# A change to a kernel

A Trainium2 kernel in raw Bass. Each change is traced through the code before it is run; then its result is given, and at the end why.

## The inputs

From the reference program:

~~~python
kernel_name = 'mk_adj_preln_d2_adj_r2_510ff8'
_drawn_inputs = setup_inputs
def setup_inputs(seed: int=0):
    np.random.seed(seed)
    _w = jnp.asarray
    def _rec_inputs():
        import jax
        import jax.numpy as jnp
        _gk = jax.random.key(seed)
        x = -0.000929 + 1 * jax.random.normal(jax.random.fold_in(_gk, 1), (4096, 128), jnp.float32)
        _a = jax.random.bernoulli(jax.random.fold_in(_gk, 2), 0.00390625, (4096, 4096))
        _a = jnp.logical_or(_a, jnp.eye(4096, dtype=bool))
        _af = _a.astype(jnp.float32)
        _af = _af * jax.random.uniform(jax.random.fold_in(_gk, 3), (4096, 4096), jnp.float32, 0.05, 1)
        adj = _af
        return (x, adj)
    x, adj = _rec_inputs()
    def _L0_gnn_setup():
        import jax, jax.numpy as jnp
        import numpy as np
        N = 4096
        H = 128
        key = jax.random.key(seed)
        k_x, k_A, k_W = jax.random.split(key, 3)
        x = jax.random.normal(k_x, (N, H), dtype=jnp.float32)
        A = jax.random.uniform(k_A, (N, N), dtype=jnp.float32)
        alpha = jnp.array([0.5], dtype=jnp.float32)
        bound = 1.0 / np.sqrt(H)
        W = jax.random.uniform(k_W, (H, H), dtype=jnp.float32, minval=-bound, maxval=bound)
        b = jnp.zeros((H,), dtype=jnp.float32)
        t = jnp.zeros((1,), dtype=jnp.float32)
        return {'t': t, 'x': x, 'A': A, 'alpha': alpha, 'W': W, 'b': b}
    _L0_gnn_all = _L0_gnn_setup()
    _L0_gnn_in = {k: v for k, v in _L0_gnn_all.items() if k in ('t', 'alpha', 'W', 'b')}
    del _L0_gnn_all
    def _L1_gnn_setup():
        import jax, jax.numpy as jnp
        import numpy as np
        def _lap_mul(A, x):
            d = 1.0 / jnp.sqrt(jnp.sum(A, axis=-1))
            return d[:, None] * (A @ (d[:, None] * x))
        key = jax.random.key(seed)
        k1, k2, k3, k4, k5, k6 = jax.random.split(key, 6)
        N, D_IN, D_OUT = (2048, 128, 128)
        x = jax.random.normal(k1, (N, D_IN), dtype=jnp.float32)
        A = jax.random.uniform(k2, (N, N), dtype=jnp.float32)
        s1 = 1.0 / np.sqrt(D_IN)
        W1 = jax.random.uniform(k3, (D_IN, D_OUT), minval=-s1, maxval=s1, dtype=jnp.float32)
        b1 = jax.random.uniform(k4, (D_OUT,), minval=-s1, maxval=s1, dtype=jnp.float32)
        W2 = jax.random.uniform(k5, (D_IN, D_OUT), minval=-s1, maxval=s1, dtype=jnp.float32)
        b2 = jax.random.uniform(k6, (D_OUT,), minval=-s1, maxval=s1, dtype=jnp.float32)
        return {'x': x, 'A': A, 'W1': W1, 'b1': b1, 'W2': W2, 'b2': b2, 'sigma': 1, 'k': 4}
    _L1_gnn_all = _L1_gnn_setup()
    _L1_gnn_in = {k: v for k, v in _L1_gnn_all.items() if k in ('W1', 'b1', 'W2', 'b2')}
    del _L1_gnn_all
    return {'x': x, 'adj': adj, 'L0_gnn_t': _L0_gnn_in['t'], 'L0_gnn_alpha': _L0_gnn_in['alpha'], 'L0_gnn_W': _L0_gnn_in['W'], 'L0_gnn_b': _L0_gnn_in['b'], 'L1_gnn_W1': _L1_gnn_in['W1'], 'L1_gnn_b1': _L1_gnn_in['b1'], 'L1_gnn_W2': _L1_gnn_in['W2'], 'L1_gnn_b2': _L1_gnn_in['b2']}
def setup_inputs(seed=0):
    import zlib
    import numpy as np
    out = dict(_drawn_inputs(seed))
    spreads = {'L0_gnn_b': (0.0, 0.1)}
    factors = {'L1_gnn_b1': 2.767}
    for name, (base, spread) in spreads.items():
        noise = np.random.default_rng([zlib.crc32(name.encode()), seed]).standard_normal(out[name].shape)
        drawn = base * np.exp(spread * noise) if base else spread * noise
        out[name] = jnp.asarray(drawn.astype(out[name].dtype))
    for name, factor in factors.items():
        out[name] = (out[name] * factor).astype(out[name].dtype)
    return out
~~~

## The kernel

This version passes the check below. Parts that the changes do not touch are left out, as marked.

~~~python
from contextlib import ExitStack
import concourse.bass as bass
from concourse import mybir
F32 = mybir.dt.float32
F32R = mybir.dt.float32r
U32 = mybir.dt.uint32
ALU = mybir.AluOpType
ACT = mybir.ActivationFunctionType
AX = mybir.AxisListType
P = 128
CHUNK = 512
K = CHUNK // P
SLOTS = 4
NEAR = 4
ROW_SLOTS = 3
TOP = 8
LN_EPS = 1e-5
SIM_EPS = 1e-10
LEAK = 0.1
DMA = 16
def graph_layers(nc, x_d, at_d, alpha_d, wt_d, b_d, w1_d, b1_d, w2_d, b2_d, ident_d, out_d, u_d):
    N, H = x_d.shape
    TILES = N // P
    CHUNKS = N // CHUNK
    GROUPS = TILES // K
    LAPS = GROUPS // SLOTS
    SWEEP = CHUNKS * GROUPS
    PAIRS = CHUNKS // 2
    assert H == P and CHUNKS % 2 == 0 and GROUPS == LAPS * SLOTS and PAIRS * 2 == 8
    x_tiles = x_d.rearrange("(t p) f -> p t f", p=P)
    out_tiles = out_d.rearrange("(t p) f -> p t f", p=P)
    u_tiles = u_d.rearrange("(t p) f -> p t f", p=P)
    with ExitStack() as ctx:
        def sb(name, shape, dt=F32):
            return ctx.enter_context(nc.sbuf_tensor(name, shape, dt))
        def sem(name):
            return ctx.enter_context(nc.semaphore(name))
# ... lines 38 to 75 left out
        feat_now = sb("feat_now", [P, K, P])
# ... lines 77 to 86 left out
        KB = 1024
        arena = sb("arena", [P, 112 * KB // 4])
        arena_at = nc.sbuf_base - 112 * KB
        def region(name, offset, shape, dt=F32):
            return nc.alloc_sbuf_tensor_at(name, shape, dt, offset=arena_at + offset * KB)
        h_t = region("h_t", 32, [P, N])
        acc = region("acc", 48, [P, K, CHUNK])
        feat_a = region("feat_a", 64, [P, TILES, P])
        feat_b = [region(f"feat_b_{x}", o, [P, TILES, P], F32R) for x, o in (("hi", 0), ("lo", 16))]
        a_parts2 = [region(f"a2_{x}", o, [P, 2, K, CHUNK], F32R) for x, o in (("hi", 80), ("lo", 96))]
        z_hi = region("z_hi", 32, [P, N], F32R)
        z_lo = region("z_lo", 48, [P, N], F32R)
        z_norm = region("z_norm", 64, [P, N], F32R)
        rows = region("rows", 0, [P, 2, N])
        feat_c = [region(f"feat_c_{x}", o, [P, TILES, P], F32R) for x, o in (("hi", 80), ("lo", 96))]
        a_parts3 = [region(f"a3_{x}", o, [P, 2, K, CHUNK], F32R) for x, o in (("hi", 0), ("lo", 16))]
        gathered = [region(f"gathered{s}", o, [P, K * NEAR, P]) for s, o in enumerate((32, 40, 72))]
        y_all = region("y_all", 48, [P, N])
        near_sum = region("near_sum", 64, [P, K, P])
        out_sb = region("out_sb", 66, [P, ROW_SLOTS, K, P])
        psum = ctx.enter_context(nc.psum_tensor("psum", [P, 8, CHUNK], F32))
        BANK_W, BANK_DEG, BANK_T, BANK_Q = 2, 3, 4, 5
        BANK_PAIRS = 4
        ps_w = psum[:, BANK_W, :].rearrange("p (k f) -> p k f", k=K)
        ps_deg = psum[:, BANK_DEG, 0:K]
        ps_t = psum[:, BANK_T, :]
        ps_q = psum[:, BANK_Q, :]
        x_in = sem("x_in")
        small_in = [sem(f"small_in{i}") for i in range(8)]
        load_done = [sem(f"load_done{s}") for s in range(SLOTS)]
        pe_groups = sem("pe_groups")
        dve_groups = sem("dve_groups")
        hi_ready = sem("hi_ready")
        tile_in = [sem(f"tile_in{k}") for k in range(K)]
        tile_used = sem("tile_used")
        unread = sem("unread")
        consts = sem("consts")
        var_ready = sem("var_ready")
        rstd_ready = sem("rstd_ready")
        h_norm = sem("h_norm")
        h_ready = sem("h_ready")
        ht_psum = sem("ht_psum")
        ht_ready = sem("ht_ready")
        y1_ready = sem("y1_ready")
        y_ready = sem("y_ready")
        y_kept = sem("y_kept")
        near_psum = sem("near_psum")
        y3_ready = sem("y3_ready")
# ... lines 135 to 149 left out
        z_staged = sem("z_staged")
        pair_ready = sem("pair_ready")
        pair_free = sem("pair_free")
        row_ready = sem("row_ready")
# ... lines 154 to 158 left out
        feat_ready = sem("feat_ready")
        feat_c_ready = sem("feat_c_ready")
        u_stored = sem("u_stored")
        rows_in = [[sem(f"rows_in{s}_{k}") for k in range(K)] for s in range(ROW_SLOTS)]
        idx_ready = sem("idx_ready")
        rows_scaled = sem("rows_scaled")
        near_ready = sem("near_ready")
        b2_added = sem("b2_added")
        stored = [sem(f"stored{s}") for s in range(ROW_SLOTS)]
        def free_at_first(eng, *whats):
            for what in whats:
                eng.sem_inc(what, 1)
        EARLY = 3
        at_tiles = at_d.rearrange("c g p (k n) -> g k p c n", k=K)
        def tiles(t, c):
            return t[:, bass.ds(c * K, K)] if not isinstance(c, int) else t[:, c * K:(c + 1) * K]
        def tile_at(t, i):
            return t[:, bass.ds(i, 1)] if not isinstance(i, int) else t[:, i:i + 1]
        def cols(t, c):
            return t[:, bass.ds(c * CHUNK, CHUNK)] if not isinstance(c, int) else t[:, c * CHUNK:(c + 1) * CHUNK]
        def over_features(v):
            return v.unsqueeze(2).to_broadcast([P, K, P])
        def over_tiles(v):
            return v.unsqueeze(1).to_broadcast([P, K, P])
        def wait_apart(eng, what, value):
            eng.wait_ge(what, value)
            eng.sem_inc(unread, 1)
        def tiles_of(d, c):
            return tiles(d, c)
        def early_tile(k):
            return ring[:, SLOTS // 2 + k % 2, 0:EARLY, :]
        def arrived(eng, sweep, c, g):
            before = sweep * CHUNKS * LAPS - (EARLY * LAPS if sweep == 2 else 0)
            eng.wait_ge(load_done[g % SLOTS], (c * LAPS + (g // SLOTS + 1 + before)) * DMA)
        def split_count(sweep, c, g):
            return c * GROUPS + (g + 1 + ((sweep - 1) * SWEEP - (EARLY * GROUPS if sweep == 2 else 0)))
        block = ctx.enter_context(nc.Block())
        @block.sync
        def _(sp):
            for g in range(GROUPS):
                sp.dma_start(x_sb[:, g * K:(g + 1) * K, :], x_tiles[:, g * K:(g + 1) * K, :]).then_inc(x_in, DMA)
            def load(sweep, c, g):
                n = c * GROUPS + g + (sweep * SWEEP - (EARLY * GROUPS if sweep == 2 else 0))
                if sweep == 0 and (not isinstance(n, int) or n >= SLOTS):
                    sp.wait_ge(pe_groups, n - SLOTS + 1)
                if sweep == 1 and isinstance(n, int) and n - SLOTS < SWEEP:
                    sp.wait_ge(pe_groups, n - SLOTS + 1)
                if not isinstance(n, int) or n >= SLOTS:
                    sp.wait_ge(dve_groups, n - SLOTS + 1)
                sp.dma_start(ring[:, g % SLOTS].rearrange("p k n -> p (k n)"),
                             at_d[c, g]).then_inc(load_done[g % SLOTS], DMA)
            for sweep in range(2):
                for g in range(GROUPS):
                    load(sweep, 0, g)
                with sp.Fori(1, CHUNKS) as c:
                    for g in range(GROUPS):
                        load(sweep, c, g)
            def load_tiles(i, first):
                for k in range(K):
                    if not first or k >= 2:
                        sp.wait_ge(tile_used, i * K + k - 1)
                    sp.dma_start(early_tile(k), at_tiles[i, k][:, 0:EARLY, :]).then_inc(tile_in[k], DMA)
            sp.wait_ge(dve_groups, 2 * SWEEP)
            load_tiles(0, True)
            with sp.Fori(1, GROUPS) as i:
                load_tiles(i, False)
            for g in range(GROUPS):
                if g % SLOTS == SLOTS // 2 and g < SLOTS:
                    sp.wait_ge(tile_used, TILES)
                load(2, EARLY, g)
            with sp.Fori(EARLY + 1, CHUNKS) as c:
                for g in range(GROUPS):
                    load(2, c, g)
        @block.tensor
        def _(pe):
            def transposes(g):
                pe.wait_ge(h_ready, g + 1)
                if g >= 2:
                    pe.wait_ge(ht_ready, g - 1)
                for k in range(K):
                    last = nc.tensor.transpose(psum[:, BANK_T + g % 2, k * P:(k + 1) * P], feat_a[:, g * K + k, :], ident[:, :])
                last.then_inc(ht_psum, 1)
            def stream(sweep, c, par, feat, between):
                first = isinstance(c, int) and c == 0
                for g in range(GROUPS):
                    if sweep == 0 and first:
                        transposes(g)
                    arrived(pe, sweep, c, g)
                    for k in range(K):
                        t = g * K + k
                        last = nc.tensor.matmul(psum[:, par, :], feat[:, t, :], ring[:, g % SLOTS, k, :],
                                                start=(t == 0), stop=(t == TILES - 1))
                    last.then_inc(pe_groups, 1)
                    if between is not None:
                        between(g)
            def stream_parts(sweep, c, par, feat, a_parts, between):
                for g in range(GROUPS):
                    if sweep == 1 and isinstance(c, int) and c == 0:
                        pe.wait_ge(feat_b_ready, g + 2)
                    if sweep == 2 and g == 0:
                        pe.wait_ge(y_kept, c - 1)
                    if sweep == 2 and isinstance(c, int) and c == EARLY:
                        pe.wait_ge(feat_c_ready, g + 1)
                    pe.wait_ge(hi_ready, split_count(sweep, c, g))
                    for k in range(K):
                        for m in range(2):
                            nc.tensor.matmul(psum[:, par, :], feat[m][:, g * K + k, :], a_parts[0][:, g % 2, k, :],
                                             start=(g == k == m == 0), stop=False)
                    pe.wait_ge(dve_groups, split_count(sweep, c, g) + SWEEP)
                    for k in range(K):
                        last = nc.tensor.matmul(psum[:, par, :], feat[0][:, g * K + k, :], a_parts[1][:, g % 2, k, :],
                                                start=False, stop=(g == GROUPS - 1 and k == K - 1))
                    last.then_inc(pe_groups, 1)
                    if between is not None:
                        between(g)
            def weights(n, rhs):
                pe.wait_ge(w_used, n + 1)
                for k in range(K):
                    last = nc.tensor.matmul(ps_w[:, k, :], prod_t[:, k * P:(k + 1) * P], rhs[:, :], start=True, stop=True)
                return last
            def finish1(c, g):
                if g == 1:
                    pe.wait_ge(y1_ready, c + 1)
                    weights(c, wt)
                    for k in range(K):
                        last = nc.tensor.matmul(ps_deg[:, k:k + 1], deg_part[:, k * P:(k + 1) * P], ones[:, 0:1], start=True, stop=True)
                    last.then_inc(w_ready, 1)
            def finish2(c, g):
# ... lines 287 to 295 left out
                if g == 5:
                    pe.wait_ge(zt_split, c + 1)
                    pe.wait_ge(q_done, c + 1)
                    nc.tensor.matmul(ps_q, ones[:, :], z_sq_t[:, :], start=True, stop=True).then_inc(q_psum, 1)
            def turn_near(c):
                pe.wait_ge(near_ready, c + (ROW_SLOTS + 1))
                pe.wait_ge(y3_ready, c + 1)
                for k in range(K):
                    last = nc.tensor.transpose(ps_t[:, k * P:(k + 1) * P], near_sum[:, k, :], ident[:, :])
                last.then_inc(near_psum, 1)
            def weigh3(c):
                pe.wait_ge(y3_ready, c + 2)
                weights(c + 2 * CHUNKS, w2).then_inc(w_ready, 1)
            def even3(i, g):
                if g == 1:
                    weigh3(i * 3 - 6)
                if g == 4:
                    turn_near(i * 3 - 5)
                if g == 6:
                    weigh3(i * 3 - 5)
            def odd3(i, g):
                if g == 0:
                    turn_near(i * 3 - 4)
                if g == 2:
                    weigh3(i * 3 - 4)
                if g == 6:
                    turn_near(i * 3 - 3)
            free_at_first(pe, zt_psum, q_psum, near_psum)
            def run_sweep(stream, before, finish):
                stream(0, 0, before)
                with pe.Fori(0, CHUNKS // 2 - 1) as i:
                    for j in range(1, 3):
                        stream(i * 2 + j, j % 2, lambda g, c=i * 2 + j: finish(c, g))
                stream(CHUNKS - 1, 1, lambda g: finish(CHUNKS - 1, g))
            for i in range(1, 8):
                pe.wait_ge(small_in[i], DMA)
            pe.wait_ge(consts, 1)
            run_sweep(lambda c, par, b: stream(0, c, par, feat_a, b), None, lambda c, g: finish1(c - 1, g))
            run_sweep(lambda c, par, b: stream_parts(1, c, par, feat_b, a_parts2, b),
                      lambda g: finish1(CHUNKS - 1, g), lambda c, g: finish2(c - 1, g))
            for g in range(GROUPS):
                finish2(CHUNKS - 1, g)
            pe.wait_ge(z_done, CHUNKS + 1)
            pe.wait_ge(q_done, CHUNKS + 1)
            pe.wait_ge(w_used, 2 * CHUNKS + 1)
            for b in range(EARLY):
                nc.tensor.matmul(psum[:, b, :], zeros[:, 0:P], zeros[:, :], start=True, stop=False, skip_group_check=True)
            def early(i, k):
                pe.wait_ge(feat_ready, i + 1)
                pe.wait_ge(tile_in[k], (i + 1) * DMA)
                for b in range(EARLY):
                    last = nc.tensor.matmul(psum[:, b, :], feat_now[:, k, :], early_tile(k)[:, b, :],
                                            start=False, stop=False, skip_group_check=True)
                last.then_inc(tile_used, 1)
            def distances(i, lag):
                for k in range(K):
                    pe.wait_ge(z_staged, i * K + (k + 1))
                    for q in range(PAIRS):
                        pe.wait_ge(pair_free, (i * K + k) * PAIRS + (q + 1))
                        parts = ((pick[:, :], z_norm), (z_hi_now[:, k, :], z_hi), (z_hi_now[:, k, :], z_lo),
                                 (z_lo_now[:, k, :], z_hi))
                        for m, (lhs, rhs) in enumerate(parts):
                            for b in range(2):
                                last = nc.tensor.matmul(psum[:, BANK_PAIRS + 2 * (q % 2) + b, :], lhs, cols(rhs, 2 * q + b),
                                                        start=(m == 0), stop=(m == len(parts) - 1))
                        last.then_inc(pair_ready, 1)
                    if lag:
                        early(i - 2, k)
            for i in range(2):
                distances(i, False)
            with pe.Fori(2, GROUPS) as i:
                distances(i, True)
            for i in range(GROUPS - 2, GROUPS):
                for k in range(K):
                    early(i, k)
            pe.wait_ge(pair_free, TILES * PAIRS + 2)
            pe.wait_ge(y_kept, EARLY)
            stream_parts(2, EARLY, 1, feat_c, a_parts3, None)
            turn_near(0)
            with pe.Fori(2, CHUNKS // 2) as i:
                stream_parts(2, i * 2, 0, feat_c, a_parts3, lambda g: even3(i, g))
                stream_parts(2, i * 2 + 1, 1, feat_c, a_parts3, lambda g: odd3(i, g))
            weigh3(CHUNKS - 2)
            turn_near(CHUNKS - 1)
            weigh3(CHUNKS - 1)
        @block.scalar
        def _(act):
            for i, (to, of) in enumerate(((alpha, alpha_d), (ident, ident_d), (wt, wt_d), (w1, w1_d), (w2, w2_d),
                                          (b_row, b_d), (b1_row, b1_d), (b2_row, b2_d))):
                act.dma_start(to[:, :], of).then_inc(small_in[i], DMA)
            free_at_first(act, h1_ready, sq_ready)
            for slot in range(ROW_SLOTS):
                act.sem_inc(stored[slot], DMA)
            def h_of(g):
                act.wait_ge(h_norm, g + 1)
                nc.scalar.activation(feat_a[:, g * K:(g + 1) * K, :], h1[:, g * K:(g + 1) * K, :], ACT.Relu).then_inc(h_ready, 1)
            def ht_of(g):
                act.wait_ge(ht_psum, g + 1)
                nc.scalar.activation(cols(h_t, g), psum[:, BANK_T + g % 2, :], ACT.Copy, scale=beta[:, 0:1]).then_inc(ht_ready, 1)
            for g in range(GROUPS):
                h_of(g)
# ... lines 397 to 399 left out
            def features(c):
                act.wait_ge(norm_ready, c + 1)
                nc.scalar.activation(tiles(h1, c), norm[:, :, :], ACT.Relu)
                nc.scalar.activation(tiles(d_col, c), pow_out[:, 1, :], ACT.Copy)
                act.wait_ge(feat_b_ready, c + 1)
                for k in range(K):
                    nc.scalar.activation(feat_now[:, k, :], norm[:, k, :], ACT.Relu, scale=pow_out[:, 1, k:k + 1])
                act.drain()
                nc.scalar.activation(tiles(feat_b[0], c), feat_now[:, :, :], ACT.Copy).then_inc(h1_ready, 1)
            with act.Fori(0, CHUNKS - 1) as c:
                features(c)
            def upper(sweep, c, g, a_parts):
                act.wait_ge(pe_groups, split_count(sweep, c, g) + (SWEEP - 2))
                arrived(act, sweep, c, g)
                nc.scalar.activation(a_parts[0][:, g % 2], ring[:, g % SLOTS], ACT.Copy).then_inc(hi_ready, 1)
            def finish2(c, par, g):
                if g == 1:
                    act.wait_ge(pe_groups, c * GROUPS + (SWEEP + GROUPS))
                    act.wait_ge(w_ready, c + CHUNKS)
                    nc.scalar.activation(prod_t[:, :], psum[:, par, :], ACT.Copy).then_inc(y_ready, 1)
                if g == 4:
                    act.drain()
# ... lines 422 to 431 left out
                if g == 7:
                    act.wait_ge(q_psum, c + 2)
                    nc.scalar.activation(cols(z_norm, c), ps_q, ACT.Copy, scale=-0.5).then_inc(q_split, 1)
            def chunk2(c, before, par):
                for g in range(GROUPS):
                    upper(1, c, g, a_parts2)
                    if before is not None:
                        finish2(before, par, g)
                    elif g == 4:
                        features(CHUNKS - 1)
# ... lines 442 to 451 left out
            def similarities(i, last):
                act.wait_ge(dist_ready, i + 1)
                nc.scalar.activation(tiles(sim, i), dist[:, :, :], ACT.Exp, scale=-0.5).then_inc(sim_ready, 1)
            def rows_of(i, before):
                for k in range(K):
                    act.wait_ge(row_free, i * K + (k + 1))
                    for half_row in range(2):
                        for q in range(half_row * PAIRS // 2, (half_row + 1) * PAIRS // 2):
                            wait_apart(act, pair_ready, (i * K + k) * PAIRS + (q + 1))
                            nc.scalar.activation(rows[:, k % 2, q * 2 * CHUNK:(q + 1) * 2 * CHUNK],
                                                 psum[:, BANK_PAIRS + 2 * (q % 2):BANK_PAIRS + 2 * (q % 2) + 2, :].rearrange("p b n -> p (b n)"),
                                                 ACT.Relu, scale=-2.0, bias=tile_at(sq_col, i * K + k)).then_inc(pair_free, 1)
                        act.drain()
                        part = rows[:, k % 2, half_row * N // 2:(half_row + 1) * N // 2]
                        last = nc.scalar.activation(part, part, ACT.Copy, scale=-1.0)
                    last.then_inc(row_ready, 1)
                    if k == 1 and before:
                        similarities(i - 1, False)
            rows_of(0, False)
            with act.Fori(1, GROUPS) as i:
                rows_of(i, True)
            similarities(GROUPS - 1, True)
            def keep(c, par):
                nc.scalar.activation(cols(y_all, c), psum[:, par, :], ACT.Copy).then_inc(y_kept, 1)
            def store_out(c, slot):
                act.wait_ge(w_used, c + (2 * CHUNKS + 2))
                act.dma_start(tiles_of(out_tiles, c), out_sb[:, slot]).then_inc(stored[slot], DMA)
            def scale_rows(c, slot, uses, k):
                if isinstance(uses, int):
                    act.wait_ge(rows_in[slot][k], (uses + 1) * NEAR * DMA)
                else:
                    wait_apart(act, rows_in[slot][k], (uses + 1) * (NEAR * DMA))
                for j in range(NEAR):
                    row = gathered[slot][:, k * NEAR + j, :]
                    last = nc.scalar.activation(row, row, ACT.Copy, scale=tile_at(sim, c * K + k)[:, 0, j:j + 1])
                last.then_inc(rows_scaled, 1)
            def scale_rows_with(g, at, c, slot, uses):
                for k in range(K):
                    if g == min(at - 2 + k, at):
                        scale_rows(c, slot, uses, k)
            act.wait_ge(tile_used, TILES)
            act.wait_ge(row_free, TILES + 2)
            for b in range(EARLY):
                keep(b, b)
            for g in range(GROUPS):
                upper(2, EARLY, g, a_parts3)
                scale_rows_with(g, GROUPS - 1, 0, 0, 0)
            def keep_with(g, c, par):
                if g == 1:
                    act.wait_ge(pe_groups, split_count(2, c, GROUPS - 1) + SWEEP)
                    keep(c, par)
            with act.Fori(2, CHUNKS // 2) as i:
                for g in range(GROUPS):
                    upper(2, i * 2, g, a_parts3)
                    keep_with(g, i * 2 - 1, 1)
                    scale_rows_with(g, 2, i * 3 - 5, 1, i - 2)
                    scale_rows_with(g, 6, i * 3 - 4, 2, i - 2)
                    if g == 4:
                        store_out(i * 3 - 6, 0)
                for g in range(GROUPS):
                    upper(2, i * 2 + 1, g, a_parts3)
                    keep_with(g, i * 2, 0)
                    scale_rows_with(g, 4, i * 3 - 3, 0, i - 1)
                    if g == 1:
                        store_out(i * 3 - 5, 1)
                    if g == 5:
                        store_out(i * 3 - 4, 2)
            act.wait_ge(pe_groups, split_count(2, CHUNKS - 1, GROUPS - 1) + SWEEP)
            keep(CHUNKS - 1, 1)
            store_out(CHUNKS - 2, 0)
            for k in range(K):
                scale_rows(CHUNKS - 1, 1, (CHUNKS - 1) // ROW_SLOTS, k)
            store_out(CHUNKS - 1, 1)
            for slot in range(ROW_SLOTS):
                act.wait_ge(stored[slot], (len(range(slot, CHUNKS, ROW_SLOTS)) + 1) * DMA)
        @block.vector
        def _(dve):
            free_at_first(dve, w_used, z_done, q_done, y3_ready, feat_b_ready)
            dve.wait_ge(x_in, GROUPS * DMA)
            for t in range(TILES):
                nc.vector.bn_stats(stats[:, t, :], x_sb[:, t, :])
            dve.drain()
            for t in range(TILES):
                nc.vector.bn_aggr(mean_var[:, t, :], stats[:, t, :])
            dve.drain()
            nc.vector.tensor_scalar(var_eps[:, :], mean_var[:, :, 1], LN_EPS, None, ALU.add).then_inc(var_ready, 1)
            dve.wait_ge(small_in[0], DMA)
            nc.vector.tensor_scalar(beta[:, :], alpha[:, :], -1.0, 1.0, ALU.mult, ALU.add)
            dve.wait_ge(rstd_ready, 1)
            for t in range(TILES):
                last = nc.vector.tensor_scalar(h1[:, t, :], x_sb[:, t, :], mean_var[:, t, 0:1], rstd0[:, t:t + 1],
                                               ALU.subtract, ALU.mult)
                if t % K == K - 1:
                    last.then_inc(h_norm, 1)
            def row_sums(c, g):
                dve.drain()
                arrived(dve, 0, c, g)
                a = acc[:, :, :].rearrange("p k n -> p (k n)")
                r = ring[:, g % SLOTS].rearrange("p k n -> p (k n)")
                if g == 0:
                    nc.vector.tensor_copy(a, r).then_inc(dve_groups, 1)
                else:
                    nc.vector.tensor_tensor(a, a, r, ALU.add).then_inc(dve_groups, 1)
            def fold_sums():
                dve.drain()
                nc.vector.tensor_tensor(acc[:, 0:2, :], acc[:, 0:2, :], acc[:, 2:4, :], ALU.add)
                dve.drain()
                nc.vector.tensor_tensor(deg_part[:, :], acc[:, 0, :], acc[:, 1, :], ALU.add)
            def mix(c, par):
                dve.wait_ge(pe_groups, (c + 1) * GROUPS)
                nc.vector.scalar_tensor_tensor(out=prod_t[:, :], in0=psum[:, par, :], scalar=alpha[:, 0:1], in1=cols(h_t, c),
                                               op0=ALU.mult, op1=ALU.add).then_inc(y1_ready, 1)
            def finish1_a(c):
# ... lines 565 to 591 left out
                dve.wait_ge(h1_ready, c + 1)
                nc.vector.tensor_scalar(pow_in[:, 0, :], mean_var[:, 0:K, 1], LN_EPS, None, ALU.add).then_inc(pow_wanted, 1)
            def finish1_b(c):
                dve.wait_ge(pow_ready, c + 1)
                for k in range(K):
                    last = nc.vector.tensor_scalar(norm[:, k, :], tile_at(x_sb, c * K + k)[:, 0], mean_var[:, k, 0:1],
                                                   pow_out[:, 0, k:k + 1], ALU.subtract, ALU.mult)
                last.then_inc(norm_ready, 1)
            def finish1_c(c):
                dve.wait_ge(h1_ready, c + 2)
                nc.vector.tensor_tensor(tiles(feat_b[1], c), feat_now[:, :, :], tiles(feat_b[0], c).bitcast(F32),
                                        ALU.subtract).then_inc(feat_b_ready, 1)
            dve.wait_ge(small_in[5], DMA)
            def sums_of(c, before, par=None):
                if before is not None:
                    mix(before, par)
                for g in range(GROUPS):
                    row_sums(c, g)
                    if before is not None and g == 1:
                        finish1_a(before)
                    if before is not None and g == 2:
                        finish1_b(before)
                    if before is not None and g == 4:
                        finish1_c(before)
                fold_sums()
# ... lines 617 to 622 left out
            mix(CHUNKS - 1, 1)
            def lower(sweep, c, g, a_parts):
                dve.wait_ge(hi_ready, split_count(sweep, c, g))
                nc.vector.tensor_tensor(a_parts[1][:, g % 2], ring[:, g % SLOTS], a_parts[0][:, g % 2].bitcast(F32),
                                        ALU.subtract).then_inc(dve_groups, 1)
            def finish2(c, g):
# ... lines 629 to 641 left out
                if g == 6:
                    dve.wait_ge(zt_split, c + 1)
                    nc.vector.tensor_tensor(cols(z_lo, c), ps_t, cols(z_hi, c).bitcast(F32), ALU.subtract).then_inc(z_done, 1)
                if g == 7:
                    dve.wait_ge(q_split, c + 1)
# ... lines 647 to 649 left out
            def chunk2(c, before):
                for g in range(GROUPS):
                    lower(1, c, g, a_parts2)
                    if before is not None:
                        finish2(before, g)
                    elif g == 1:
                        finish1_a(CHUNKS - 1)
                    elif g == 2:
                        finish1_b(CHUNKS - 1)
                    elif g == 5:
                        finish1_c(CHUNKS - 1)
            dve.wait_ge(small_in[6], DMA)
            chunk2(0, None)
            with dve.Fori(1, CHUNKS) as c:
# ... lines 664 to 667 left out
            def search(i, before):
                dve.drain()
                for k in range(K):
                    wait_apart(dve, row_ready, i * K + (k + 1))
                    nc.vector.max(top8[:, k, :], rows[:, k % 2, :])
                    dve.drain()
                    nc.vector.max_index(idx8[:, k, :], top8[:, k, :], rows[:, k % 2, :]).then_inc(row_free, 1)
                    if k == 2 and before:
                        degrees(i - 1)
                dve.drain()
                nc.vector.tensor_copy(tiles(near, i), idx8[:, :, 0:NEAR])
                nc.vector.tensor_scalar(dist_in[:, :, :], top8[:, :, 0:NEAR], -1.0, SIM_EPS, ALU.mult, ALU.add).then_inc(dist_wanted, 1)
            def degrees(i):
                dve.wait_ge(sim_ready, i + 1)
                nc.vector.tensor_reduce(sim_sum[:, :], tiles(sim, i), AX.X, ALU.add)
                dve.drain()
                nc.vector.tensor_tensor(sim_deg[:, :], sim_sum[:, :], tiles(deg, i), ALU.add).then_inc(deg2_wanted, 1)
# ... lines 685 to 687 left out
            degrees(GROUPS - 1)
            def near_sums(c, slot):
                dve.wait_ge(rows_scaled, c * K + K)
                dve.wait_ge(near_psum, c + 1)
                rows_at = gathered[slot][:, :, :].rearrange("p (k j) f -> p k j f", k=K)
                nc.vector.tensor_tensor(rows_at[:, :, 0:2], rows_at[:, :, 0:2], rows_at[:, :, 2:4], ALU.add)
                dve.drain()
                nc.vector.tensor_tensor(near_sum[:, :, :], rows_at[:, :, 0], rows_at[:, :, 1], ALU.add).then_inc(near_ready, 1)
            def product(c):
                dve.wait_ge(y_kept, c + 1)
                dve.wait_ge(w_ready, c + 2 * CHUNKS)
                dve.wait_ge(near_psum, c + 2)
                nc.vector.tensor_tensor(prod_t[:, :], ps_t, cols(y_all, c), ALU.add).then_inc(y3_ready, 1)
            def outputs(c, slot, uses):
                dve.wait_ge(w_ready, c + (2 * CHUNKS + 1))
                dve.wait_ge(stored[slot], (uses + 1) * DMA)
                for k in range(K):
                    last = nc.vector.scalar_tensor_tensor(out=out_sb[:, slot, k, :], in0=ps_w[:, k, :], scalar=tile_at(d2_col, c * K + k),
                                                          in1=tile_at(x_sb, c * K + k)[:, 0, :], op0=ALU.mult, op1=ALU.add)
                last.then_inc(w_used, 1)
            def even3(i, g):
                if g == 0:
                    product(i * 3 - 6)
                if g == 2:
                    outputs(i * 3 - 6, 0, i - 2)
                if g == 3:
                    near_sums(i * 3 - 5, 1)
                if g == 5:
                    product(i * 3 - 5)
                if g == 7:
                    outputs(i * 3 - 5, 1, i - 2)
                    near_sums(i * 3 - 4, 2)
            def odd3(i, g):
                if g == 1:
                    product(i * 3 - 4)
                if g == 3:
                    outputs(i * 3 - 4, 2, i - 2)
                if g == 5:
                    near_sums(i * 3 - 3, 0)
            dve.wait_ge(b2_added, GROUPS)
            dve.sem_inc(near_ready, ROW_SLOTS)
            for g in range(GROUPS):
                lower(2, EARLY, g, a_parts3)
            near_sums(0, 0)
            with dve.Fori(2, CHUNKS // 2) as i:
                for g in range(GROUPS):
                    lower(2, i * 2, g, a_parts3)
                    even3(i, g)
                for g in range(GROUPS):
                    lower(2, i * 2 + 1, g, a_parts3)
                    odd3(i, g)
            product(CHUNKS - 2)
            outputs(CHUNKS - 2, 0, (CHUNKS - 2) // ROW_SLOTS)
            near_sums(CHUNKS - 1, 1)
            product(CHUNKS - 1)
            outputs(CHUNKS - 1, 1, (CHUNKS - 1) // ROW_SLOTS)
        @block.gpsimd
        def _(pool):
            nc.gpsimd.memset(neg_half[:, :], -0.5)
            nc.gpsimd.memset(half[:, :, :], 0.5)
            nc.gpsimd.memset(pick[:, :].bitcast(F32), 0.0)
            nc.gpsimd.memset(zeros[:, :], 0.0)
            pool.drain()
            nc.gpsimd.memset(pick[0:1, :].bitcast(F32), 1.0)
            pool.drain()
            nc.gpsimd.memset(pick[P // 2:P // 2 + 1, :].bitcast(F32), 1.0)
# ... lines 754 to 756 left out
            nc.gpsimd.tensor_tensor(rstd0[:, :], var_eps[:, :], neg_half[:, :], ALU.pow).then_inc(rstd_ready, 1)
            with pool.Fori(0, CHUNKS) as c:
                pool.wait_ge(pow_wanted, c + 1)
                nc.gpsimd.tensor_tensor(pow_out[:, :, :], pow_in[:, :, :],
                                        neg_half[:, 0:2 * K].rearrange("p (a k) -> p a k", a=2), ALU.pow).then_inc(pow_ready, 1)
            def stage(i, k):
                at = (bass.ds((i * K + k) * P, P) if not isinstance(i, int) else slice((i * K + k) * P, (i * K + k + 1) * P))
                nc.gpsimd.tensor_copy(z_hi_now[:, k, :], z_hi[:, at].bitcast(F32))
                nc.gpsimd.tensor_copy(z_lo_now[:, k, :], z_lo[:, at].bitcast(F32)).then_inc(z_staged, 1)
            def roots(i):
                pool.wait_ge(dist_wanted, i + 1)
                nc.gpsimd.tensor_tensor(dist[:, :, :], dist_in[:, :, :], half[:, :, :], ALU.pow).then_inc(dist_ready, 1)
            def scaled(i, first):
# ... lines 770 to 772 left out
                if not first:
                    pool.wait_ge(tile_used, i * K)
                    pool.wait_ge(u_stored, i * DMA)
                nc.gpsimd.tensor_tensor(feat_now[:, :, :], tiles(h1, i), over_features(tiles(d2_col, i)),
                                        ALU.mult).then_inc(feat_ready, 1)
                pool.drain()
                pool.dma_start(tiles_of(u_tiles, i), feat_now[:, :, :]).then_inc(u_stored, DMA)
                nc.gpsimd.tensor_copy(tiles(feat_c[0], i), feat_now[:, :, :])
                pool.drain()
                nc.gpsimd.tensor_tensor(tiles(feat_c[1], i), feat_now[:, :, :], tiles(feat_c[0], i).bitcast(F32),
                                        ALU.subtract).then_inc(feat_c_ready, 1)
            def add_b2(i):
                nc.gpsimd.tensor_tensor(tiles(x_sb, i), tiles(x_sb, i), over_tiles(b2_row[:, :]), ALU.add).then_inc(b2_added, 1)
            def step(i, before):
                add_b2(i)
                for k in range(K):
                    pool.wait_ge(pair_ready, (i * K + k + 1) * PAIRS)
                    stage(i + 1, k)
                if before:
                    scaled(i - 1, before == "first")
                roots(i)
            pool.wait_ge(small_in[7], DMA)
            pool.wait_ge(z_done, CHUNKS + 1)
            for k in range(K):
# ... lines 797 to 804 left out
            scaled(GROUPS - 1, False)
            pool.wait_ge(u_stored, GROUPS * DMA)
            def gather(c, slot):
                pool.wait_ge(near_ready, c + 1)
                nc.gpsimd.tensor_copy(idx_now[:, slot, :].rearrange("p (k j) -> p k j", k=K), tiles(near, c)).then_inc(idx_ready, 1)
                wait_apart(pool, idx_ready, c + 1)
                for m in range(K * NEAR):
                    nc.gpsimd.indirect_dma_start(
                        out=gathered[slot][:, m, :], out_offset=None, in_=u_d,
                        in_offset=bass.IndirectOffsetOnAxis(ap=idx_now[:, slot, m:m + 1], axis=0)).then_inc(rows_in[slot][m // NEAR], DMA)
            whole = CHUNKS // ROW_SLOTS
            with pool.Fori(0, whole) as i:
# ... lines 817 to 820 left out
def kernel(x, adj, L0_gnn_t, L0_gnn_alpha, L0_gnn_W, L0_gnn_b, L1_gnn_W1, L1_gnn_b1, L1_gnn_W2, L1_gnn_b2):
# ... lines 822 to 839 left out
    ins = [nc.dram_tensor(f"in_{k}", a.shape, mybir.dt.from_np(a.dtype), kind="ExternalInput").ap() for k, a in arrays.items()]
    out = nc.dram_tensor("out", (n, h), F32, kind="ExternalOutput").ap()
    scratch = nc.dram_tensor("scaled_features", (n, h), F32, kind="Internal").ap()
# ... lines 843 to 846 left out
~~~

## The check

Each version is built for the chip and then run in the instruction-level simulator with its race detector on. The run must end, and the outputs must be finite and agree with the reference within bounds. A version can fail by a data race, a semaphore race, a deadlock, NaN or inf, wrong values, a read of memory that it has not written, or a refusal by the build. The simulator fills memory that was never written with NaN and refuses most reads of bytes that still belong to an earlier tile.

## Change 1, to the kernel above

~~~diff
--- before.py
+++ after.py
@@ -12,6 +12,7 @@
 K = CHUNK // P
 SLOTS = 4
 NEAR = 4
+EARLY = 3
 ROW_SLOTS = 3
 TOP = 8
 LN_EPS = 1e-5
@@ -98,6 +99,7 @@
         z_lo = region("z_lo", 48, [P, N], F32R)
         z_norm = region("z_norm", 64, [P, N], F32R)
         rows = region("rows", 0, [P, 2, N])
+        last_tiles = region("last_tiles", 48, [P, K, EARLY, CHUNK])
         feat_c = [region(f"feat_c_{x}", o, [P, TILES, P], F32R) for x, o in (("hi", 80), ("lo", 96))]
         a_parts3 = [region(f"a3_{x}", o, [P, 2, K, CHUNK], F32R) for x, o in (("hi", 0), ("lo", 16))]
         gathered = [region(f"gathered{s}", o, [P, K * NEAR, P]) for s, o in enumerate((32, 40, 72))]
@@ -106,6 +108,7 @@
         out_sb = region("out_sb", 66, [P, ROW_SLOTS, K, P])
         psum = ctx.enter_context(nc.psum_tensor("psum", [P, 8, CHUNK], F32))
         BANK_W, BANK_DEG, BANK_T, BANK_Q = 2, 3, 4, 5
+        BANKS3 = (0, 3)
         BANK_PAIRS = 4
         ps_w = psum[:, BANK_W, :].rearrange("p (k f) -> p k f", k=K)
         ps_deg = psum[:, BANK_DEG, 0:K]
@@ -168,7 +171,6 @@
         def free_at_first(eng, *whats):
             for what in whats:
                 eng.sem_inc(what, 1)
-        EARLY = 3
         at_tiles = at_d.rearrange("c g p (k n) -> g k p c n", k=K)
         def tiles(t, c):
             return t[:, bass.ds(c * K, K)] if not isinstance(c, int) else t[:, c * K:(c + 1) * K]
@@ -220,11 +222,15 @@
                     sp.dma_start(early_tile(k), at_tiles[i, k][:, 0:EARLY, :]).then_inc(tile_in[k], DMA)
             sp.wait_ge(dve_groups, 2 * SWEEP)
             load_tiles(0, True)
-            with sp.Fori(1, GROUPS) as i:
+            with sp.Fori(1, GROUPS - 1) as i:
                 load_tiles(i, False)
-            for g in range(GROUPS):
-                if g % SLOTS == SLOTS // 2 and g < SLOTS:
-                    sp.wait_ge(tile_used, TILES)
+            for g in range(SLOTS // 2):
+                load(2, EARLY, g)
+            sp.wait_ge(pair_ready, TILES * PAIRS)
+            for k in range(K):
+                sp.dma_start(last_tiles[:, k], at_tiles[GROUPS - 1, k][:, 0:EARLY, :]).then_inc(tile_in[k], DMA)
+            sp.wait_ge(tile_used, TILES - K)
+            for g in range(SLOTS // 2, GROUPS):
                 load(2, EARLY, g)
             with sp.Fori(EARLY + 1, CHUNKS) as c:
                 for g in range(GROUPS):
@@ -251,22 +257,22 @@
                     last.then_inc(pe_groups, 1)
                     if between is not None:
                         between(g)
-            def stream_parts(sweep, c, par, feat, a_parts, between):
+            def stream_parts(sweep, c, bank, feat, a_parts, between):
                 for g in range(GROUPS):
                     if sweep == 1 and isinstance(c, int) and c == 0:
                         pe.wait_ge(feat_b_ready, g + 2)
-                    if sweep == 2 and g == 0:
+                    if sweep == 2 and g == 0 and not (isinstance(c, int) and c == EARLY):
                         pe.wait_ge(y_kept, c - 1)
                     if sweep == 2 and isinstance(c, int) and c == EARLY:
                         pe.wait_ge(feat_c_ready, g + 1)
                     pe.wait_ge(hi_ready, split_count(sweep, c, g))
                     for k in range(K):
                         for m in range(2):
-                            nc.tensor.matmul(psum[:, par, :], feat[m][:, g * K + k, :], a_parts[0][:, g % 2, k, :],
+                            nc.tensor.matmul(psum[:, bank, :], feat[m][:, g * K + k, :], a_parts[0][:, g % 2, k, :],
                                              start=(g == k == m == 0), stop=False)
                     pe.wait_ge(dve_groups, split_count(sweep, c, g) + SWEEP)
                     for k in range(K):
-                        last = nc.tensor.matmul(psum[:, par, :], feat[0][:, g * K + k, :], a_parts[1][:, g % 2, k, :],
+                        last = nc.tensor.matmul(psum[:, bank, :], feat[0][:, g * K + k, :], a_parts[1][:, g % 2, k, :],
                                                 start=False, stop=(g == GROUPS - 1 and k == K - 1))
                     last.then_inc(pe_groups, 1)
                     if between is not None:
@@ -340,11 +346,11 @@
             pe.wait_ge(w_used, 2 * CHUNKS + 1)
             for b in range(EARLY):
                 nc.tensor.matmul(psum[:, b, :], zeros[:, 0:P], zeros[:, :], start=True, stop=False, skip_group_check=True)
-            def early(i, k):
+            def early(i, k, tile):
                 pe.wait_ge(feat_ready, i + 1)
                 pe.wait_ge(tile_in[k], (i + 1) * DMA)
                 for b in range(EARLY):
-                    last = nc.tensor.matmul(psum[:, b, :], feat_now[:, k, :], early_tile(k)[:, b, :],
+                    last = nc.tensor.matmul(psum[:, b, :], feat_now[:, k, :], tile[:, b, :],
                                             start=False, stop=False, skip_group_check=True)
                 last.then_inc(tile_used, 1)
             def distances(i, lag):
@@ -360,21 +366,22 @@
                                                         start=(m == 0), stop=(m == len(parts) - 1))
                         last.then_inc(pair_ready, 1)
                     if lag:
-                        early(i - 2, k)
+                        early(i - 2, k, early_tile(k))
             for i in range(2):
                 distances(i, False)
             with pe.Fori(2, GROUPS) as i:
                 distances(i, True)
-            for i in range(GROUPS - 2, GROUPS):
-                for k in range(K):
-                    early(i, k)
+            for k in range(K):
+                early(GROUPS - 2, k, early_tile(k))
+            def last_early(g):
+                if g < K:
+                    early(GROUPS - 1, g, last_tiles[:, g])
+            stream_parts(2, EARLY, BANKS3[1], feat_c, a_parts3, last_early)
             pe.wait_ge(pair_free, TILES * PAIRS + 2)
-            pe.wait_ge(y_kept, EARLY)
-            stream_parts(2, EARLY, 1, feat_c, a_parts3, None)
             turn_near(0)
             with pe.Fori(2, CHUNKS // 2) as i:
-                stream_parts(2, i * 2, 0, feat_c, a_parts3, lambda g: even3(i, g))
-                stream_parts(2, i * 2 + 1, 1, feat_c, a_parts3, lambda g: odd3(i, g))
+                stream_parts(2, i * 2, BANKS3[0], feat_c, a_parts3, lambda g: even3(i, g))
+                stream_parts(2, i * 2 + 1, BANKS3[1], feat_c, a_parts3, lambda g: odd3(i, g))
             weigh3(CHUNKS - 2)
             turn_near(CHUNKS - 1)
             weigh3(CHUNKS - 1)
@@ -471,8 +478,8 @@
             with act.Fori(1, GROUPS) as i:
                 rows_of(i, True)
             similarities(GROUPS - 1, True)
-            def keep(c, par):
-                nc.scalar.activation(cols(y_all, c), psum[:, par, :], ACT.Copy).then_inc(y_kept, 1)
+            def keep(c, bank):
+                nc.scalar.activation(cols(y_all, c), psum[:, bank, :], ACT.Copy).then_inc(y_kept, 1)
             def store_out(c, slot):
                 act.wait_ge(w_used, c + (2 * CHUNKS + 2))
                 act.dma_start(tiles_of(out_tiles, c), out_sb[:, slot]).then_inc(stored[slot], DMA)
@@ -489,38 +496,39 @@
                 for k in range(K):
                     if g == min(at - 2 + k, at):
                         scale_rows(c, slot, uses, k)
-            act.wait_ge(tile_used, TILES)
             act.wait_ge(row_free, TILES + 2)
-            for b in range(EARLY):
-                keep(b, b)
             for g in range(GROUPS):
                 upper(2, EARLY, g, a_parts3)
+                if g == K:
+                    act.wait_ge(tile_used, TILES)
+                    for b in range(EARLY):
+                        keep(b, b)
                 scale_rows_with(g, GROUPS - 1, 0, 0, 0)
-            def keep_with(g, c, par):
+            def keep_with(g, c, bank):
                 if g == 1:
                     act.wait_ge(pe_groups, split_count(2, c, GROUPS - 1) + SWEEP)
-                    keep(c, par)
+                    keep(c, bank)
             with act.Fori(2, CHUNKS // 2) as i:
                 for g in range(GROUPS):
                     upper(2, i * 2, g, a_parts3)
-                    keep_with(g, i * 2 - 1, 1)
+                    keep_with(g, i * 2 - 1, BANKS3[1])
                     scale_rows_with(g, 2, i * 3 - 5, 1, i - 2)
                     scale_rows_with(g, 6, i * 3 - 4, 2, i - 2)
                     if g == 4:
                         store_out(i * 3 - 6, 0)
                 for g in range(GROUPS):
                     upper(2, i * 2 + 1, g, a_parts3)
-                    keep_with(g, i * 2, 0)
+                    keep_with(g, i * 2, BANKS3[0])
                     scale_rows_with(g, 4, i * 3 - 3, 0, i - 1)
                     if g == 1:
                         store_out(i * 3 - 5, 1)
                     if g == 5:
                         store_out(i * 3 - 4, 2)
-            act.wait_ge(pe_groups, split_count(2, CHUNKS - 1, GROUPS - 1) + SWEEP)
-            keep(CHUNKS - 1, 1)
-            store_out(CHUNKS - 2, 0)
             for k in range(K):
                 scale_rows(CHUNKS - 1, 1, (CHUNKS - 1) // ROW_SLOTS, k)
+            act.wait_ge(pe_groups, split_count(2, CHUNKS - 1, GROUPS - 1) + SWEEP)
+            keep(CHUNKS - 1, BANKS3[1])
+            store_out(CHUNKS - 2, 0)
             store_out(CHUNKS - 1, 1)
             for slot in range(ROW_SLOTS):
                 act.wait_ge(stored[slot], (len(range(slot, CHUNKS, ROW_SLOTS)) + 1) * DMA)
@@ -737,8 +745,8 @@
                     lower(2, i * 2 + 1, g, a_parts3)
                     odd3(i, g)
             product(CHUNKS - 2)
+            near_sums(CHUNKS - 1, 1)
             outputs(CHUNKS - 2, 0, (CHUNKS - 2) // ROW_SLOTS)
-            near_sums(CHUNKS - 1, 1)
             product(CHUNKS - 1)
             outputs(CHUNKS - 1, 1, (CHUNKS - 1) // ROW_SLOTS)
         @block.gpsimd
~~~

### Trace

1. The hunks in order.
- `EARLY = 3` moves to module level; the value is unchanged.
- New `last_tiles`, arena offset 48 KiB, `[P, 4, 3, 512]` fp32. `BANKS3 = (0, 3)` is new.
- sp: `load_tiles` runs for i = 0..6. Then come `load(2, EARLY, 0..1)`, a wait on `pair_ready`, four DMAs into `last_tiles` on `tile_in[k]`, a wait `tile_used >= 28`, and the other loads.
- pe: `stream_parts` takes a bank, and the `y_kept` wait is dropped for c = 3. `early` takes its tile. `early(7, k)` moves into the stream of chunk 3, and the `pair_free` wait moves behind that stream.
- act: `keep(0..2)` moves to g == 4 of chunk 3, behind `tile_used >= 32`. The tail scales rows before `keep(7)`.
- dve: `near_sums(7, 1)` moves before `outputs(6)`.

2. Constants: TILES = 32, CHUNKS = GROUPS = 8, K = 4, SLOTS = 4, LAPS = 2, SWEEP = 64, PAIRS = 4. `last_tiles` takes 4*3*512*4 = 24576 B, so 48 to 72 KiB. The latest old owners there are `z_lo` (48-64) and `z_norm` (64-80). Later owners are `y_all` (48-64), `near_sum` (64-66) and `out_sb` (66-72). `gathered[2]` begins at 72 and is clear.

3. Could the DMA into `last_tiles` overwrite z data still in use? `sp.wait_ge(pair_ready, TILES * PAIRS)` asks for 128, which is the last distance matmul of tile 31. From the distances on, PE is the only reader of `z_norm`. Pool copies `z_lo` in `stage`, whose `z_staged` PE awaited before those matmuls. All reads precede the wait, so this closes.

4. Could later owners overwrite `last_tiles` before PE reads it? Act's `keep(b, b)` follows `act.wait_ge(tile_used, TILES)`, reached only when `early(7, 3)` has finished. DVE writes `near_sum` after `lower(2, EARLY, 7)`, which waits for a `hi_ready` that act raises at g = 7, after its g == 4 wait. `out_sb` comes later still. Closed by the act wait.

5. Banks. Chunk 3 accumulates in bank 3 while the partial sums of chunks 0..2 remain in banks 0..2 and the pair banks are 4..7. Bank 3 formerly held `ps_deg`, last used in sweeps before `pe.wait_ge(w_used, 2 * CHUNKS + 1)`; its reader in `finish1_a` is partly left out. Chunk 4 restarts bank 0 behind `y_kept >= 3`, so keeps 0..2 are done. Chunk 5 restarts bank 3 behind `y_kept >= 4`, so keep(3) is done. `weigh3(0)` uses bank 2 after chunk 4's wait. `turn_near(0)` uses bank 4 behind the moved `pair_free >= 130`. No collision appears.

6. Does the interleaving deadlock? PE finishes `early(6, 3)`, so `tile_used` = 28. Pool's `scaled(7)` can write `feat_now`, raising `feat_ready` to 8, and sp can load ring slots 2 and 3. PE's g = 0 uses slot 0, then `early(7, 0)`; g = 3 ends with `early(7, 3)` and `tile_used` = 32. Act at g = 4 needs only `pe_groups` up to group 2 before `upper`, then `tile_used` 32, both produced without act's help beyond group 3. PE's group 7 needs `feat_c_ready` 8, which `scaled(7)` supplies. No cycle.

7. The tails. `scale_rows(7)` needs the gather of chunk 7, which waits `near_ready >= 8` = 3 + near_sums(0..4); satisfied. `near_sums(7)` waits `rows_scaled` 32 and `near_psum` 8, i.e. 1 + turn_near(0..6), and `turn_near(6)` is in `odd3(3, 6)`. `turn_near(7)` needs `near_ready` 11, supplied by it. `weigh3(7)` needs `w_used` 24, supplied by `outputs(6)`, which needs `weigh3(6)` only. The order is free of cycles.

8. The count on `tile_in[k]`: seven loads plus the last give 8 * 16 = 128, which `early(7, k)` asks for. `early(6, k)` asks for 7 * 16 = 112. The question is whether the eighth DMA can be in flight before the seventh has been consumed, since both raise the same semaphore.

9. In the old code, `load_tiles(7, k)` waited `tile_used >= 27 + k`. `early(6, k)` brings `tile_used` to 25 + k, so the seventh load had always landed and been awaited first.

10. In the new code the seventh loads wait `tile_used >= 23 + k`: 23, 24, 25, 26 for k = 0..3. The value 25 comes from `early(6, 0)` and 26 from `early(6, 1)`. After issuing k = 3, sp therefore knows that `early(6, 0)` and `early(6, 1)` are complete; k = 0 and k = 1 are ordered.

11. For k = 2 and k = 3, the waits sp meets next are these. `load(2, EARLY, 0)` has n = 24 + 104 = 128 and waits `dve_groups >= 125`; g = 1 waits 126. Both hold since the earlier wait for 128. `pair_ready >= 128` also already holds: `tile_used` 26 comes after all distances in PE order. Nothing makes sp wait for `early(6, 2)` or `early(6, 3)`; `sp.wait_ge(tile_used, TILES - K)` stands after the four new DMAs.

12. So `sp.dma_start(last_tiles[:, 2], ...).then_inc(tile_in[2], DMA)` can issue while the seventh load into `early_tile(2)` is in flight, and PE's `early(6, 2)` then waits `tile_in[2] >= 112` with 96 settled and two DMAs able to add 16. The same holds for k = 3. Does queue order rescue it? Both are issued from sp, but the Trainium skill's DMA page says completion is not FIFO per issuing engine, and that two DMAs in flight sharing one semaphore can satisfy a wait before the first has landed; it asks for one semaphore per in-flight slot. The wait at 112 can be met by different increments.

13. The destinations are disjoint (ring slot against the arena), so this is not two writes to one place. The consequence would be PE reading `early_tile(2)` early, but the ambiguous increment on `tile_in[2]` comes first.

14. Remaining operands: `last_tiles[:, g]` is `[P, 3, 512]` fp32, and `tile[:, b, :]` is one 512-column moving operand with fp32 `feat_now`, the same form as the ring tile. Legal by shape and width. Each of the four slices is written by its DMA before `early(7, g)`, which awaits the full 128 after both loads.

15. Weighing: storage, banks, waits for progress and tails all close as far as the printed lines show. The one open fault is the pair of unordered increments on `tile_in[2]` and `tile_in[3]`; the program lacks the ordering on every schedule, though a simulator completing one queue's DMAs in order could overlook it. The forecast is a semaphore race at the waits of `early(6, 2)` and `early(6, 3)`.

Verdict before the run: it fails with a semaphore race (chance of passing: 19 in 100).

### Result

The version failed with a semaphore race.

~~~text
SemaphoreRace: SP (I-323) increments semaphore 118:tile_in2 from 112 to 128 and is not ordered after PE (I-1847)'s wait for it >= 112, which can be met by SP (I-305) (incremented it to 112) and also by this update: on hardware the wait may pass after either.
~~~

## Trying a fix

Steps 10 to 12 found this: `tile_in2` is `tile_in[2]`, 112 is the wait of `early(6, 2)`, and 112 to 128 is the `last_tiles` DMA. Each such DMA must follow PE's wait; `tile_used >= 25 + k`, raised by `early(6, k)`, supplies that, for `tile_in[3]` too.

~~~diff
--- before.py
+++ after.py
@@ -229,4 +229,5 @@
             sp.wait_ge(pair_ready, TILES * PAIRS)
             for k in range(K):
+                sp.wait_ge(tile_used, TILES - 2 * K + k + 1)
                 sp.dma_start(last_tiles[:, k], at_tiles[GROUPS - 1, k][:, 0:EARLY, :]).then_inc(tile_in[k], DMA)
             sp.wait_ge(tile_used, TILES - K)
~~~

The four new waits ask for 25, 26, 27 and 28, each raised only after PE's wait for 112 on the same `tile_in[k]`. PE's `early(6, k)` needs the seventh loads and `scaled(6)`, neither of which follows the new waits, so no cycle arises. The early loads into `last_tiles` and the interleaving remain. The remaining risk is a fault the first one hid, such as the left-out reader of `ps_deg` in bank 3; the printed counts and storage otherwise close. Chance of passing: 87 in 100.

The patched version passed the check.

The run confirms that no race, deadlock or wrong value remains in the simulator; the patched version was not run on a chip. The patch cures the fault but gives up the overlap of the `last_tiles` loads for k = 2 and 3 with `early(6, k)`. For k = 0 and 1 the new waits, for 25 and 26, add nothing, since the seventh load of k = 3 already waited for 26. "Each such DMA must follow PE's wait" is too strong: following the seventh load's landing, or a semaphore of its own, would also do. The later wait for `TILES - K` now adds nothing.

## Why change 1 failed

The rule: for a wait for at least a count, an increment that it did not count is safe when ordered after the wait, or after the increments that it counted; here it was ordered after neither. The message names the two increments and the wait, and the Trainium skill's DMA page warns of two DMAs in flight on one semaphore. Before the change, the wait for 27 + k protected the eighth load. A chip could be harmed: partial completions of both DMAs could add up to 16, and PE would read a ring tile that has not fully landed.

The trace in hindsight. The forecast was right, and steps 10 to 12 decided it. The count in step 6's "Act at g = 4 needs only `pe_groups` up to group 2 before `upper`" holds: `split_count(2, 3, 4)` is 69, plus 62 gives 131, and chunk 3 starts at 128, so it needs the third group, g = 2 counted from 0; its "only" leaves out the `load_done` wait of `arrived` in `upper`. Step 7 is false in saying that `outputs(6)` needs `weigh3(6)` only: `outputs` also waits `stored[0]` for 48, which `store_out(3, 0)` supplies, and in the new order it stands behind `near_sums(7, 1)` on dve. Neither omission makes a cycle. Step 5 rested partly on the left-out reader in `finish1_a`; the patched version keeps chunk 3 in bank 3 and passes. The failing result settles step 15's doubt whether the simulator would overlook the pair.

To carry over. When a DMA is moved ahead of the wait that followed the consumer of the previous DMA on the same semaphore, check that the earlier count has been awaited, or the earlier DMA is known to have landed, before the new increment can be issued, even if the destinations are disjoint.
